# A change to a kernel

A Trainium2 kernel in raw Bass. Each change is traced through the code before it is run; then its result is given, and at the end why.

## The inputs

The reference program's inputs, by name, type and shape:

~~~text
x: float32 [2, 1024, 256]
ctx_1024: float32 [2, 77, 256]
mask_Bx1xS2_if1: int32 [2, 1, 77]
L0_attn_w_attn: float32 [256, 768]
L0_attn_b_attn: float32 [768]
L0_attn_w_proj: float32 [256, 256]
L0_attn_b_proj: float32 [256]
L0_xattn_Wq: float32 [256, 256]
L0_xattn_bq: float32 [256]
L0_xattn_Wk: float32 [256, 256]
L0_xattn_bk: float32 [256]
L0_xattn_Wv: float32 [256, 256]
L0_xattn_bv: float32 [256]
L0_xattn_Wo: float32 [256, 256]
L0_xattn_bo: float32 [256]
L0_ffn_centroids: float32 [8, 256]
L0_ffn_ln_g: float32 [8, 256]
L0_ffn_ln_b: float32 [8, 256]
L0_ffn_w1: float32 [8, 1024, 256]
L0_ffn_b1: float32 [8, 1024]
L0_ffn_w2: float32 [8, 256, 1024]
L0_ffn_b2: float32 [8, 256]
L1_attn_W_qkv: float32 [256, 3072]
L1_attn_b_qkv: float32 [3072]
L1_attn_W_out: float32 [1024, 256]
L1_attn_b_out: float32 [256]
L1_xattn_w_q: float32 [256, 256]
L1_xattn_b_q: float32 [256]
L1_xattn_w_k: float32 [256, 256]
L1_xattn_b_k: float32 [256]
L1_xattn_w_v: float32 [256, 256]
L1_xattn_b_v: float32 [256]
L1_xattn_w_o: float32 [256, 256]
L1_xattn_b_o: float32 [256]
L1_ffn_ln1_w: float32 [256]
L1_ffn_ln2_w: float32 [256]
L1_ffn_wq: float32 [256, 256]
L1_ffn_wk: float32 [256, 256]
L1_ffn_wv: float32 [256, 256]
L1_ffn_wo: float32 [256, 256]
L1_ffn_gate_w: float32 [8, 256]
L1_ffn_w1: float32 [8, 512, 256]
L1_ffn_w2: float32 [8, 256, 512]
L1_ffn_w3: float32 [8, 512, 256]
~~~

## The kernel

This version passes the check below. Parts that the changes do not touch are left out, as marked.

~~~python
import numpy as np
import concourse.bass as bass
from concourse import mybir
from contextlib import ExitStack
F32 = mybir.dt.float32
BF16 = mybir.dt.bfloat16
I32 = mybir.dt.int32
ALU = mybir.AluOpType
ACT = mybir.ActivationFunctionType
AX = mybir.AxisListType
B, S, D = 2, 1024, 256
T = B * S
P = 128
NT = T // P
KD = D // P
C = 256
NC = T // C
CT = C // P
SC = 77
HEADS = 16
E = 8
R = 256
# ... lines 23 to 51 left out
def wait(eng, sem, value):
    if not isinstance(value, int) or value > 0:
        eng.wait_ge(sem, value)
# ... lines 55 to 64 left out
    def sb(self, name, shape, dt=F32):
        return self.ctx.enter_context(self.nc.sbuf_tensor(f"{self.name}_{name}", shape, dt))
    def ps(self, name, shape, dt=F32):
        return self.ctx.enter_context(self.nc.psum_tensor(f"{self.name}_{name}", shape, dt))
    def sem(self, name):
        self.sems.append(self.nc.alloc_semaphore(name=f"{self.name}_{name}"))
        return self.sems[-1]
    def block(self):
        return self.nc.Block()
def setup_stage(nc, G, x):
    with Stage(nc, "init") as st:
# ... lines 76 to 78 left out
        with st.block() as block:
            @block.sync
            def _(sp):
                sp.dma_start(G["X"][:], x.rearrange("(t p) d -> p t d", p=P)).then_inc(loaded, 16)
                sp.wait_ge(loaded, 16)
            @block.gpsimd
            def _(pool):
# ... lines 86 to 91 left out
                def select(t, view, pattern, base, mult, op, fill):
                    pool.affine_select(out=view, in_=view, compare_op=op, fill=fill, base=base,
                                       pattern=pattern, channel_multiplier=mult).then_inc(shaped, 1)
# ... lines 95 to 107 left out
def token_stage(nc, G, tag, *, norm, attn=None, resid=None, units=(), rope=False, wide=None,
# ... lines 109 to 112 left out
    n_units = len(units)
# ... lines 114 to 118 left out
    SETS = [list(range(s, min(s + 4, n_units))) for s in range(0, n_units, 4)]
    NS = len(SETS)
    USET = len(SETS[0]) if SETS else 0
# ... lines 122 to 125 left out
    with Stage(nc, tag) as st:
# ... lines 127 to 138 left out
        if rope:
            cos = st.sb("cos", [P, T])
            sin = st.sb("sin", [P, T])
            t1 = st.sb("t1", [P, 4, C])
            t2 = st.sb("t2", [P, 4, C])
# ... lines 144 to 150 left out
        if NS:
            fo = [st.sb(f"f{p}", [P, USET, C]) for p in range(2)]
        if NS and wide is None:
            rr = [st.sb(f"r{p}", [P, USET, C]) for p in range(2)]
            parts = [st.sb(f"parts{p}", [P, USET, 3, C], BF16) for p in range(2)]
        HPG = v_cols // hd if wv is not None else 0
        if HPG:
            vst = [st.sb(f"v{p}", [P, CT, HPG, hd + 1]) for p in range(2)]
        psY = [st.ps(f"psY{p}", [P, CT, D]) for p in range(2)]
        psX = [st.ps(f"psX{p}", [P, CT, KD, P]) for p in range(2)]
        psP = [st.ps(f"psP{p}", [P, 512]) for p in range(RP)]
        w_ld, o_ld = st.sem("weights_loaded"), [st.sem(f"attn_loaded{p}") for p in range(2)]
        y_ready, y_free = st.sem("y_ready"), st.sem("y_free")
# ... lines 164 to 170 stand in the diff
        kept = st.sem("kept")
        loads = []
        if attn:
            loads += [(wo[:], attn[1].rearrange("(k p) n -> p k n", p=P))]
# ... lines 175 to 190 left out
        if rope:
            loads += [(cos[:], G["cos"]), (sin[:], G["sin"])]
        n_loads = 16 * len(loads)
        def set_buffer(piece, s):
            c, p, r = piece
            return (p, r) if NS == 1 else (s % 2, c * (NS // 2) + s // 2)
        def stores(piece, s):
            c, p, r = piece
            b = set_buffer(piece, s)[0]
            if wide is not None:
                dst = wide[SETS[s][0] * P:(SETS[s][-1] + 1) * P, bass.ds(c * C, C)]
# ... lines 202 to 208 left out
        store_per_use = n_store[0] if SETS else 0
        assert all(n == store_per_use for n in n_store)
        def store(eng, piece):
            c, p, r = piece
            for s in range(NS):
                b = set_buffer(piece, s)[0]
                if wide is not None:
                    eng.wait_ge(act_free, c * n_units + SETS[s][-1] + 1)
                else:
                    eng.wait_ge(parts_ready, c * NS + s + 1)
                for dst, src in stores(piece, s):
                    eng.dma_start(dst, src).then_inc(f_out[b], 16)
            if wv is not None:
                eng.wait_ge(dve_free, (c + 1) * sum(dve_frees))
                for t in range(CT):
                    dst = (outs[:, :, bass.ds(c * CT + t, 1), :].rearrange("g p t x -> p g (t x)") if wide is not None
# ... lines 225 to 228 left out
        def all_stored(eng):
            for p in range(2):
                if NS:
                    eng.wait_ge(f_out[p], (NC // 2 if NS == 1 else NC * NS // 2) * store_per_use)
                if wv is not None:
                    eng.wait_ge(v_out[p], NC // 2 * 16 * CT)
        with st.block() as block:
            @block.sync
            def _(sp):
                for dst, src in loads:
                    sp.dma_start(dst, src).then_inc(w_ld, 16)
                def step(front, back):
                    if front and attn:
                        c, p, r = front
                        wait(sp, y_ready, c - 1)
                        if narrow:
                            view = attn[0].rearrange("(k e) o f t -> e k o f t", e=2)
# ... lines 246 to 265 left out
            def _(pe):
# ... lines 267 to 273 left out
                def step(first, front, back):
                    if first and attn:
# ... lines 276 to 279 left out
                        wait(pe, y_free, c - 1)
                        for t in range(CT):
                            for k in range(kf):
                                mm = pe.matmul(psY[p][:, t, :], ot[p][:, k, t * P:(t + 1) * P], wo[:, k, :],
                                               start=(k == 0), stop=(k == kf - 1))
                        mm.then_inc(y_ready, 1)
                    if back:
# ... lines 287 to 298 left out
                        for n, job in enumerate(jobs[:NU]):
# ... lines 300 to 302 left out
                            for k in range(KD):
                                if job[0] == "f":
                                    m = job[1]
                                    mm = pe.matmul(psP[slot][:, 0:C], wfs[:, k, m * P:(m + 1) * P], xT[p][:, k, :],
                                                   start=(k == 0), stop=(k == KD - 1))
                                elif wv is not None:
                                    w = min(512, v_cols)
                                    _, t, v = job
                                    mm = pe.matmul(psP[slot][:, 0:w], xT[p][:, k, t * P:(t + 1) * P],
                                                   wvs[:, k, v * w:(v + 1) * w], start=(k == 0), stop=(k == KD - 1))
                                else:
                                    t = job[1]
                                    mm = pe.matmul(psP[slot][:, 0:E], xT[p][:, k, t * P:(t + 1) * P], wg[:, k, :],
                                                   start=(k == 0), stop=(k == KD - 1))
                            mm.then_inc(pu_ready, 1)
                    if front:
                        c, p, r = front
                        pe.wait_ge(xn_ready, c + 1)
                        wait(pe, xT_ready, c - 1)
                        for t in range(CT):
                            for k in range(KD):
                                mm = pe.transpose(psX[p][:, t, k, :], xn[p][:, t, k * P:(k + 1) * P], G["ident"][:])
                        mm.then_inc(turned, 1)
                in_stages(pe, NC, step)
            @block.scalar
            def _(act):
                def step(front, back):
# ... lines 330 to 335 left out
                    if back:
# ... lines 337 to 339 left out
                        for s in range(NS):
                            b, uses = set_buffer(back, s)
                            us = SETS[s]
                            if not rope:
                                wait(act, f_out[b], uses * store_per_use)
                                for i, u in enumerate(us):
                                    act.wait_ge(pu_ready, c * NU + u + 1)
                                    slot = (p * NU + u) % RP
# ... lines 348 to 362 stand in the diff
                        wait(act, pu_ready, (c - 1) * NU)
                        if fscale is None:
                            act.activation(xT[p][:].rearrange("p k (t q) -> p t k q", q=P), psX[p][:], ACT.Copy
                                           ).then_inc(xT_ready, 1)
                        else:
                            act.activation(xT[p][:, 0, :].rearrange("p (t q) -> p t q", q=P), psX[p][:, :, 0, :],
                                           ACT.Copy, scale=fsc[:, 0:1])
                            act.activation(xT[p][:, 1, :].rearrange("p (t q) -> p t q", q=P), psX[p][:, :, 1, :],
                                           ACT.Copy, scale=fsc[:, 1:2]).then_inc(xT_ready, 1)
                two_halves(act, NC, step)
            @block.vector
            def _(dve):
                if HPG:
                    for p in range(2):
                        dve.memset(vst[p][:, :, :, hd:hd + 1], 1.0)
                dve.wait_ge(w_ld, n_loads)
                dve.drain()
                def moments(src, c, q, rms):
                    for t in range(CT):
                        dve.bn_stats(stats[:, t, :], src(t))
                    dve.drain()
                    for t in range(CT):
                        ins = dve.bn_aggr(mv[:, t, :], stats[:, t, :])
                    if rms:
                        dve.drain()
                        dve.tensor_tensor(ms[:, :, 0:1], mv[:, :, 0:1], mv[:, :, 0:1], ALU.mult)
                        dve.drain()
# ... lines 390 to 393 left out
                    dve.drain()
                def step(front, back):
                    if front:
# ... lines 397 to 399 left out
                        if attn:
                            dve.wait_ge(y_ready, c + 1)
                            dve.tensor_tensor(rows, psY[p][:], rows, ALU.add).then_inc(y_free, 1)
                            if attn[2] is not None:
                                dve.drain()
                                dve.tensor_tensor(rows, rows, bo[:], ALU.add)
                            dve.drain()
                        keep = None
                        moments(row, c, 0, norm == "rms")
                        wait(dve, turned, c - 1)
# ... lines 410 to 417 left out
                        elif norm == "rms":
                            dve.drain()
                            dve.tensor_tensor(xn[p][:], xn[p][:], ln2s[:], ALU.mult).then_inc(xn_ready, 1)
                            dve.drain()
                            dve.tensor_copy(G["Z"][:, bass.ds(c * CT, CT), :], xn[p][:])
                        elif norm == "ln_ln":
                            ins.then_inc(xn_ready, 1)
                            dve.drain()
                            dve.tensor_copy(G["Y"][:, bass.ds(c * CT, CT), :], xn[p][:])
                            moments(lambda t: xn[p][:, t, :], c, 1, False)
                            for t in range(CT):
                                dve.tensor_scalar(G["Z"][:, bass.ds(c * CT + t, 1), :], xn[p][:, t:t + 1, :],
                                                  mv[:, t, 0:1], rs[:, t, :], ALU.subtract, ALU.mult)
                        elif norm == "ln_rms":
                            dve.drain()
                            dve.tensor_copy(G["Y"][:, bass.ds(c * CT, CT), :], xn[p][:])
                            moments(lambda t: xn[p][:, t, :], c, 1, True)
                            for t in range(CT):
                                ins = dve.tensor_scalar(xn[p][:, t, :], xn[p][:, t, :], rs[:, t, :], None, ALU.mult)
                            ins.then_inc(xn_ready, 1)
                        dve.drain()
                    if back:
                        c, p, r = back
                        for s in range(NS):
                            b, uses = set_buffer(back, s)
                            if rope:
                                for i, u in enumerate(SETS[s]):
                                    for k, (tt, tab) in enumerate(((t1, cos), (t2, sin))):
                                        n = 2 * u + k
                                        dve.wait_ge(pu_ready, c * NU + n + 1)
                                        slot = (p * NU + n) % RP
                                        m = u + k * n_units
                                        dve.scalar_tensor_tensor(tt[:, i, :], psP[slot][:, 0:C], bfs[:, m:m + 1],
# ... lines 451 to 464 stand in the diff
                            wait(dve, v_out[p], r * 16 * CT)
                        if n_rows_units:
                            for t in range(CT):
                                for v in range(v_parts):
                                    n = n_units + n_rot + t * v_parts + v
                                    dve.wait_ge(pu_ready, c * NU + n + 1)
                                    slot = (p * NU + n) % RP
                                    if wv is not None:
                                        w = min(512, v_cols)
                                        hp = w // hd
                                        out = vst[p][:, t, v * hp:(v + 1) * hp, 0:hd]
                                        src = psP[slot][:, 0:w].rearrange("p (h r) -> p h r", r=hd)
                                        if bv is not None:
                                            dve.tensor_tensor(out, src, bvs[:, v * w:(v + 1) * w].rearrange(
                                                "p (h r) -> p h r", r=hd), ALU.add).then_inc(dve_free, 1)
# ... lines 480 to 485 left out
                        dve.drain()
                two_halves(dve, NC, step)
def context_stage(nc, G, tag, ctxT, wk, bk, wv, bv, mask, k_out, v_out, mask_out):
    W = B * SC
    with Stage(nc, tag) as st:
# ... lines 491 to 493 left out
        parts = st.sb("parts", [P, KD, 3, W], BF16)
# ... lines 495 to 503 left out
        with st.block() as block:
            @block.sync
            def _(sp):
# ... lines 507 to 510 left out
                sp.dma_start(bvs[:], bv.partition_broadcast(SC)).then_inc(loaded, 16)
# ... lines 512 to 514 left out
                for hg in range(HEADS // 4):
                    at = hg % 2 * 64
                    for b in range(B):
                        sp.dma_start(k_out[:, hg, b].rearrange("i f s -> f i s"),
                                     parts[at:at + 64, hg // 2, :, b * SC:(b + 1) * SC]).then_inc(stored, 16)
# ... lines 520 to 528 left out
            def _(pe):
# ... lines 530 to 534 left out
                for b in range(B):
                    for k in range(KD):
                        mm = pe.matmul(psV[b][0:SC, 0:D], cT[:, k, b * SC:(b + 1) * SC], wvs[:, k, :],
                                       start=(k == 0), stop=(k == KD - 1))
                mm.then_inc(ready, 1)
            @block.vector
            def _(dve):
                dve.memset(v[:, :, :, 16:17], 1.0)
                dve.wait_ge(loaded, 16 * (n - 1))
                if mask is not None:
                    dve.tensor_scalar(mf[:], mi[:], 0.0, None, ALU.not_equal)
                    dve.drain()
# ... lines 547 to 551 left out
                for m in range(KD):
                    dve.tensor_scalar(f[:, m, :], psK[m][:, 0:W], bks[:, m:m + 1], None, ALU.add)
                    if mask is not None:
                        dve.drain()
                        dve.tensor_tensor(f[:, m, :], f[:, m, :], mf[:], ALU.mult)
                dve.drain()
                dve.tensor_copy(parts[:, :, 0, :], f[:])
                dve.drain()
                dve.tensor_tensor(r[:], f[:], parts[:, :, 0, :], ALU.subtract)
                dve.drain()
                dve.tensor_copy(parts[:, :, 1, :], r[:])
                dve.drain()
# ... lines 564 to 567 left out
                dve.drain()
# ... lines 569 to 575 left out
def attention_stage(nc, G, tag, *, q, k, v, o, causal=False, cross=False, mask=None, sums=None):
    H, hd = 4, 16
    n_groups = (HEADS // H) * B
    KT = [(0, SC)] if cross else [(i * P, P) for i in range(S // P)]
    NK = SC if cross else S
    QT = S // P
    scale = float(hd) ** -0.5
# ... lines 583 to 585 left out
    units1 = [(None, h) for h in range(H)] if cross else [(t, h) for t in range(QT) for h in range(H)]
    NS = len(units1)
    ugs = [(qh, i, max(0, k0 - 512 * qh) if causal else 0) for qh in range(2) for i, (k0, _) in enumerate(KT)
           if not causal or k0 < 512 * (qh + 1)]
    NUG, NST = len(ugs), len(ugs) * H
    HALF = [ug[0] for ug in ugs].index(1) * H
    RING = 3
    VC = H * (hd + 1)
    VT = 1 if cross else QT
    n_turns = 1 if cross else 2
    TR = H * QT // n_turns
    if not cross:
        due = spread([(t + 1) * P if causal else S for t, _ in units1],
                     [512 - ugs[u // H][2] for u in range(NST)], 0)
        INVERT_AT = NS // 2 if causal else NS // 4
    with Stage(nc, tag) as st:
        qs = [st.sb(f"qs{p}", [P, 2, H, 512], BF16) for p in range(3)]
# ... lines 603 to 609 stand in the diff
        if sums is not None:
            sm, inv = st.sb("sums", [P, H * S // P]), st.sb("inverses", [P, H * S // P])
        mx = st.sb("mx", [P, 2, H, QT // 2])
        neg = st.sb("neg", [TR, P])
        nres = st.sb("nres", [TR, P])
        nparts = [[st.sb(f"nparts{p}{w}", [TR, 3, P], BF16) for w in range(n_turns)] for p in range(3)]
        ps1 = [st.ps(f"rows{p}", [P, S]) for p in range(2)]
        ps2 = [st.ps(f"cols{p}", [P, 512]) for p in range(2)]
        psO = st.ps("out", [P, S])
        ld = [st.sem(f"loaded{p}") for p in range(3)]
        mld = [[st.sem(f"max_placed{p}{w}") for w in range(n_turns)] for p in range(3)]
        if sums is not None:
            sums_out, sums_in = st.sem("sums_out"), st.sem("sums_in")
# ... lines 623 to 625 left out
        s_ready, s_free = st.sem("rows_ready"), st.sem("rows_free")
        mt_ready, mt_done, neg_ready = st.sem("max_turned"), st.sem("max_read"), st.sem("neg_ready")
        st_ready, ex_done, pv_done = st.sem("cols_ready"), st.sem("exp_done"), st.sem("pv_done")
        o_copied, lb_ready = st.sem("out_copied"), st.sem("sums_ready")
        rec_done, o_done = st.sem("sums_inverted"), st.sem("out_done")
        stored = [st.sem(f"stored{p}") for p in range(3)]
        n_ld = 2 * len(Q_PARTS) + (mask is not None) + 1
        with st.block() as block:
            @block.sync
            def _(sp):
                def load(p, g):
                    for i in range(len(Q_PARTS)):
# ... lines 638 to 641 left out
                        if cross:
# ... lines 643 to 649 left out
                    if cross:
                        yield (vs[p][0:SC, 0].rearrange("p h x -> p (h x)"),
                               v.rearrange("g b p x -> (g b) p x")[bass.ds(g, 1)].rearrange("o p x -> p (o x)"))
                    else:
                        yield (vs[p][:].rearrange("p (a t) h x -> p a (t h x)", a=2),
# ... lines 655 to 661 stand in the diff
                    sp.dma_start(sums[1, p].rearrange("(p x) -> p x", p=P), inv[:]).then_inc(inv_out, 16)
                    sp.wait_ge(inv_out, 16 * (g + 1))
                    wait(sp, o_done, g)
                    for h in range(H):
                        sp.dma_start(rec[32 * h:32 * h + hd, :], sums[1, p, h * S:(h + 1) * S].partition_broadcast(hd)
                                     ).then_inc(inv_in, 16)
                def place(piece, w):
                    g, p, r = piece
                    sp.wait_ge(neg_ready, n_turns * g + w + 1)
                    for i in range(3):
                        dst = qs[p][K1 + i:K1 + i + 1]
                        dst = dst if n_turns == 1 else dst[:, w:w + 1]
                        sp.dma_start(dst.rearrange("p a h (t q) -> p (a h t) q", q=P),
                                     nparts[p][w][:, i, :]).then_inc(mld[p][w], 16)
                def step(front, back):
# ... lines 677 to 679 left out
                    if front:
                        g, p, r = front
                        wait(sp, pv_done, (g - 2) * NUG)
                        for dst, src in load(p, g):
                            sp.dma_start(dst, src).then_inc(ld[p], 16)
# ... lines 685 to 687 left out
                    if back:
# ... lines 689 to 692 left out
                        if sums is not None and not first:
                            exchange(back[0] - 1, (back[1] + 2) % 3)
                in_thirds(sp, n_groups, step)
                if sums is not None:
                    exchange(n_groups - 1, (n_groups - 1) % 3)
            @block.gpsimd
            def _(pool):
                for p in (1, 2):
                    pool.memset(ks[p][base:K2], 1.0)
                    pool.drain()
                    if mask is not None:
                        pool.memset(qs[p][base:K2], 1.0)
                        pool.drain()
                if sums is not None:
                    pool.memset(rec[:], 0.0)
                    pool.drain()
                pool.memset(pool_tick[:], 0.0).then_inc(ones_set[1], 1)
                def step(front, back):
                    if back:
                        g, p, r = back
                        if sums is not None:
                            pool.wait_ge(inv_in, 16 * H * (g + 1))
# ... lines 715 to 721 stand in the diff
                                           .rearrange("a f t -> f a t"),
                                           on[p][32 * h:32 * h + 16, :].rearrange("f (a t) -> f a t", a=2)
                                           ).then_inc(stored[p], 16)
                in_thirds(pool, n_groups, step)
                for p in range(3):
                    pool.wait_ge(stored[p], (n_groups - p + 2) // 3 * H * 16)
            @block.tensor
            def _(pe):
# ... lines 730 to 739 stand in the diff
                    else:
                        wait(pe, s_free, g * NS - 1)
                    if n_turns == 2 and s == NS // 2 + 1:
                        pe.wait_ge(mt_done, n_turns * g + 1)
                    if cross:
                        for t in range(QT):
                            at = 512 * (t // 4) + SC * (t % 4)
                            mm = pe.matmul(dst[:, at:at + SC], qs[p][0:K1, t // 4, h, t % 4 * P:(t % 4 + 1) * P],
                                           ks[p][0:K1, h, :], start=True, stop=True)
                    else:
                        n = (t + 1) * P if causal else S
                        for a in range(0, n, 512):
                            b = min(n, a + 512)
                            diag = causal and b == n
                            mm = pe.matmul(dst[:, a:b], qs[p][0:K1, t // 4, h, t % 4 * P:(t % 4 + 1) * P],
                                           ks[p][0:K1, a // 512, h, 0:b - a], start=True, stop=not diag)
                            if diag:
                                mm = pe.matmul(dst[:, n - P:n], G["identb"][:], G["maskS"][:], start=False, stop=True)
                    mm.then_inc(s_ready, 1)
                def rows_units(front, first, last):
                    for s in range(first, last):
                        rows_unit(front, s)
                        if n_turns == 2 and s == NS // 2:
                            turn_max(front, 0)
                def turn_max(front, w):
                    g = front[0]
                    pe.wait_ge(s_free, g * NS + (w + 1) * NS // n_turns)
                    part = (mx[:] if n_turns == 1 else mx[:, w:w + 1]).rearrange("p a h t -> p (a h t)")
                    pe.transpose(ps1[1][0:TR, 0:P], part, G["ident"][:]).then_inc(mt_ready, 1)
                def cols_unit(back, u):
# ... lines 770 to 773 left out
                    dst = ps2[u % 2]
# ... lines 775 to 779 left out
                    keys = ks[p][0:K2, h, :] if cross else ks[p][0:K2, k0 // 512, h, k0 % 512:k0 % 512 + rows]
                    mm = pe.matmul(dst[0:rows, 0:512 - c0], keys,
                                   qs[p][0:K2, qh, h, c0:512], start=True, stop=not diag)
                    if diag:
                        mm = pe.matmul(dst[:, 0:P], G["identb"][:], G["maskT"][:], start=False, stop=True)
                    mm.then_inc(st_ready, 1)
                def values_unit(back, ug, part=None):
# ... lines 787 to 790 left out
                    if part != 1:
                        pe.wait_ge(ex_done, g * NST + (ug + 1) * H)
                        if ug == 0:
                            wait(pe, o_copied, g)
                    whole = part is None or i == 0
                    mid = (c0 + 512) // 2
                    a, b = (c0, 512) if whole else ((c0, mid) if part == 0 else (mid, 512))
                    if not (part == 1 and whole):
                        for h in range(H):
                            mm = pe.matmul(psO[32 * h:32 * h + hd + 1, 512 * qh + a:512 * qh + b],
                                           vs[p][0:rows, i, h, :], pr[ug % RING][0:rows, h, a:b],
# ... lines 802 to 811 stand in the diff
                        pe.wait_ge(ld[front[1]], 16 * n_ld * (front[2] + 1))
                        rows_units(front, 0, NS)
                    if not back:
                        turn_max(front, n_turns - 1)
                        pe.wait_ge(ones_set[0], 1)
# ... lines 817 to 821 left out
                    s = 0
                    for u in range(NST):
                        cols_unit(back, u)
                        if cross:
                            if u == H - 1:
# ... lines 827 to 833 stand in the diff
                        if u % 2 and u >= H:
                            values_unit(back, u // H - 1, u % H // 2)
                        if front and due[u] > s:
                            if s == 0:
                                pe.wait_ge(ld[front[1]], 16 * n_ld * (front[2] + 1))
                            rows_units(front, s, due[u])
                            s = due[u]
                    values_unit(back, NUG - 1)
# ... lines 842 to 848 stand in the diff
                def step(front, back):
                    if not back:
                        return
                    g, p, r = back
                    for u in range(NST):
                        ug, h = u // H, u % H
                        qh, i, c0 = ugs[ug]
                        rows = KT[i][1]
                        act.wait_ge(st_ready, g * NST + u + 1)
                        if h == 0 and ug >= RING:
                            act.wait_ge(pv_done, g * NUG + ug - RING + 1)
# ... lines 860 to 867 stand in the diff
                dve.memset(ks[0][base:K2], 1.0)
                if mask is not None:
                    dve.memset(qs[0][base:K2], 1.0)
                dve.drain()
                dve.memset(G["tick"][:], 0.0).then_inc(ones_set[0], 1)
                dve.memset(psO[:], 0.0).then_inc(out_zeroed, 1)
                def invert_sums(g):
                    if sums is not None:
                        dve.wait_ge(sums_in, 16 * (g + 1))
                        wait(dve, inv_out, 16 * g)
                        dve.reciprocal(inv[:], sm[:]).then_inc(rec_done, 1)
                        return
                    dve.wait_ge(lb_ready, g + 1)
                    wait(dve, o_done, g)
                    dve.reciprocal(rec[:], ps1[0][:]).then_inc(rec_done, 1)
                def negate_max(front, w):
                    g, p, r = front
                    wait(dve, mld[p][w], 16 * 3 * r)
                    dve.wait_ge(mt_ready, n_turns * g + w + 1)
                    dve.tensor_scalar(neg[:], ps1[1][0:TR, 0:P], -1.0, None, ALU.mult).then_inc(mt_done, 1)
                    dve.drain()
                    parts = nparts[p][w]
                    dve.tensor_copy(parts[:, 0, :], neg[:])
                    dve.drain()
                    dve.tensor_tensor(nres[:], neg[:], parts[:, 0, :], ALU.subtract)
                    dve.drain()
                    dve.tensor_copy(parts[:, 1, :], nres[:])
                    dve.drain()
                    dve.tensor_tensor(parts[:, 2, :], nres[:], parts[:, 1, :], ALU.subtract).then_inc(neg_ready, 1)
                def maxima(front, invert=None):
                    g, p, r = front
                    for s, (t, h) in enumerate(units1):
                        if invert is not None and s == INVERT_AT:
# ... lines 901 to 913 stand in the diff
                def step(front, back):
                    later = back and (not isinstance(back[0], int) or back[0] > 0)
                    if front and cross:
                        maxima(front)
                        if later:
                            invert_sums(back[0] - 1)
                    elif front:
# ... lines 921 to 925 left out
def wide_attention_stage(nc, G, tag, *, q, k, v, o):
    hd = 64
    n_groups = HEADS * B
    QT = S // P
    scale = float(hd) ** -0.5
    NS = QT
    NST = 2 * QT
    RING = 8
# ... lines 934 to 936 left out
    due = [min(NS, max(0, -(-NS * (u + 1 - FIRST_ROWS) // (LAST_ROWS - FIRST_ROWS)))) for u in range(NST)]
    TURN = LAST_ROWS + 1
    with Stage(nc, tag) as st:
# ... lines 940 to 944 left out
        sums = [st.sb(f"sums{h}", [P, 512]) for h in range(2)]
        osb = st.sb("osb", [P, 512])
        rec = st.sb("rec", [P, 512])
        on = [st.sb(f"on{p}", [P, 512]) for p in range(2)]
        mx = st.sb("mx", [P, QT])
        neg = [st.sb(f"neg{p}", [QT, P]) for p in range(2)]
        ps1 = [st.ps(f"rows{p}", [P, S]) for p in range(2)]
        ps2 = [st.ps(f"cols{p}", [P, 512]) for p in range(2)]
        psO = st.ps("out", [P, 512])
# ... lines 954 to 958 left out
        s_ready, s_free = st.sem("rows_ready"), st.sem("rows_free")
# ... lines 960 to 962 left out
        o_copied, rec_done, o_done = st.sem("out_copied"), st.sem("sums_inverted"), st.sem("out_done")
        stored = [st.sem(f"stored{p}") for p in range(2)]
        n_ld = 2
        with st.block() as block:
            @block.sync
            def _(sp):
                sp.wait_ge(ones_set, 1)
                def step(front, back):
                    if front:
                        g, p, r = front
                        feats, cols = bass.ds(r * 64, 64), slice(p * S, (p + 1) * S)
                        wait(sp, st_ready, (g - 1) * NST)
                        sp.dma_start(kf[p][0:64, :], k[feats, cols]).then_inc(ld[p], 16)
                        sp.dma_start(qf[p][0:64, :], q[feats, cols]).then_inc(ld[p], 16)
                        wait(sp, pv_done, (g - 1) * QT)
# ... lines 978 to 985 left out
            def _(pool):
                def step(front, back):
                    if back:
                        g, p, r = back
                        for u in range(2, NST):
                            i, h = u // 2, u % 2
                            if i == 1:
                                wait(pool, lb_ready, g)
                            elif h == 0:
                                pool.drain()
                            pool.wait_ge(ex_done, g * NST + u + 1)
                            pool.tensor_tensor(sums[h][:], pr[h][:] if i == 1 else sums[h][:], pr[u % RING][:],
                                               ALU.add).then_inc(added, 1)
# ... lines 999 to 1002 left out
                def store(g, p, r):
                    pool.wait_ge(o_done, g + 1)
                    for h in range(2):
                        pool.dma_start(o[bass.ds(r * 64, 64), p * S + 512 * h:p * S + 512 * (h + 1)],
                                       on[p][64 * h:64 * (h + 1), :]).then_inc(stored[p], 16)
# ... lines 1008 to 1011 left out
            def _(pe):
                pe.wait_ge(ones_set, 1)
                def rows_unit(front, s):
# ... lines 1015 to 1017 left out
                    if s >= 2:
                        pe.wait_ge(s_free, g * NS + s - 1)
                    elif s == 1:
                        wait(pe, neg_ready, g)
                    else:
                        wait(pe, s_free, g * NS - 1)
                    for a in range(0, S, 512):
                        mm = pe.matmul(ps1[s % 2][:, a:a + 512], qs[:, s * P:(s + 1) * P], ks[:, a:a + 512],
                                       start=True, stop=True)
                    mm.then_inc(s_ready, 1)
                def turn_max(front):
                    pe.wait_ge(s_free, (front[0] + 1) * NS)
                    pe.transpose(ps1[1][0:QT, 0:P], mx[:], G["ident"][:]).then_inc(mt_ready, 1)
# ... lines 1031 to 1037 left out
                def values_unit(back, i):
                    g, p, r = back
                    pe.wait_ge(ex_done, g * NST + 2 * i + 2)
                    if i == 0:
                        pe.wait_ge(vld[p], 16 * (r + 1))
                        wait(pe, o_copied, g)
                    for h in range(2):
                        mm = pe.matmul(psO[64 * h:64 * (h + 1), :], vs[p][:, i, 0:hd], pr[(2 * i + h) % RING][:],
                                       start=(i == 0), stop=(i == QT - 1))
                    mm.then_inc(pv_done, 1)
                def spread_sums(g):
                    pe.wait_ge(added, (g + 1) * NADD)
                    wait(pe, rec_done, g)
                    for h in range(2):
                        mm = pe.matmul(psL[64 * h:64 * (h + 1), :], G["ones"][:, 0:64], sums[h][:],
                                       start=True, stop=True)
                    mm.then_inc(lb_ready, 1)
# ... lines 1055 to 1155 left out
        psB, psT_ = st.ps("before", [P, KN * E]), st.ps("totals", [P, KN * E])
# ... lines 1157 to 1249 left out
def expert_stage(nc, G, tag, K, sorted_rows, results, table, *, F, w1, w2, w3=None, b1=None, b2=None, g=None, b=None):
# ... lines 1251 to 1255 left out
    with Stage(nc, tag) as st:
# ... lines 1257 to 1277 left out
        with st.block() as block:
# ... lines 1279 to 1309 left out
            def _(pe):
                def step(front, back):
                    if back:
                        j, p, r = back
                        pe.wait_ge(xT_ready, j + 1)
                        for n in range(UP):
# ... lines 1316 to 1319 left out
                            for k in range(KD):
                                mm = pe.matmul(psU[n % 4][:, 0:R], ws[p][:, k, m * P:(m + 1) * P], xT[p][:, k, :],
# ... lines 1322 to 1325 left out
                        for t in range(RT):
                            for m in range(NF):
                                mm = pe.matmul(psD[p][:, t, :], h[p][:, m, t * P:(t + 1) * P], w2s[p][:, m, :],
# ... lines 1329 to 1386 left out
def combine_stage(nc, G, tag, K, results, place, weight, add, out=None):
# ... lines 1388 to 1390 left out
        X = G["X"]
# ... lines 1392 to 1420 left out
    G = {"cos": A["cos"], "sin": A["sin"]}
# ... lines 1422 to 1482 left out
    hd = D // HEADS
# ... lines 1484 to 1532 left out
~~~

## The check

Each version is built for the chip and then run in the instruction-level simulator with its race detector on. The run must end, and the outputs must be finite and agree with the reference within bounds. A version can fail by a data race, a semaphore race, a deadlock, NaN or inf, wrong values, a read of memory that it has not written, or a refusal by the build. The simulator fills memory that was never written with NaN and refuses most reads of bytes that still belong to an earlier tile.

## Change 1, to the kernel above

~~~diff
--- before.py
+++ after.py
@@ -164,7 +164,6 @@
         var_ready, sd_ready = st.sem("var_ready"), st.sem("sd_ready")
         xn_ready, turned, xT_ready = st.sem("xn_ready"), st.sem("turned"), st.sem("xT_ready")
         pu_ready, act_free, dve_free = st.sem("proj_ready"), st.sem("proj_free_act"), st.sem("proj_free_dve")
-        f_ready, h_ready, r_ready, m_ready = st.sem("f_ready"), st.sem("h_ready"), st.sem("r_ready"), st.sem("m_ready")
         parts_ready = st.sem("parts_ready")
         f_out = [st.sem(f"f_stored{p}") for p in range(2)]
         v_out = [st.sem(f"v_stored{p}") for p in range(2)]
@@ -348,15 +347,6 @@
                                     bias = bfs[:, u:u + 1] if bf is not None else 0.0
                                     act.activation(fo[b][:, i, :], psP[slot][:, 0:C], ACT.Identity if bf is not None
                                                    else ACT.Copy, bias=bias).then_inc(act_free, 1)
-                                if wide is not None:
-                                    continue
-                                act.drain()
-                            else:
-                                act.wait_ge(f_ready, c * NS + s + 1)
-                                wait(act, f_out[b], uses * store_per_use)
-                            act.activation(parts[b][:, :, 0, :], fo[b][:], ACT.Copy).then_inc(h_ready, 1)
-                            act.wait_ge(r_ready, c * NS + s + 1)
-                            act.activation(parts[b][:, :, 1, :], rr[b][:], ACT.Copy).then_inc(m_ready, 1)
                     if front:
                         c, p, r = front
                         act.wait_ge(turned, c + 1)
@@ -451,14 +441,19 @@
                                                                  tab[:, bass.ds(c * C, C)], ALU.add, ALU.mult
                                                                  ).then_inc(dve_free, 1)
                                 dve.drain()
-                                wait(dve, h_ready, c - 1)
-                                dve.tensor_tensor(fo[b][:], t1[:], t2[:], ALU.add).then_inc(f_ready, 1)
+                                dve.tensor_tensor(fo[b][:], t1[:], t2[:], ALU.add)
+                                dve.drain()
                             if wide is not None:
                                 continue
-                            dve.wait_ge(h_ready, c * NS + s + 1)
-                            dve.tensor_tensor(rr[b][:], fo[b][:], parts[b][:, :, 0, :], ALU.subtract
-                                              ).then_inc(r_ready, 1)
-                            dve.wait_ge(m_ready, c * NS + s + 1)
+                            wait(dve, f_out[b], uses * store_per_use)
+                            if not rope:
+                                dve.wait_ge(act_free, c * n_units + SETS[s][-1] + 1)
+                            dve.tensor_copy(parts[b][:, :, 0, :], fo[b][:])
+                            dve.drain()
+                            dve.tensor_tensor(rr[b][:], fo[b][:], parts[b][:, :, 0, :], ALU.subtract)
+                            dve.drain()
+                            dve.tensor_copy(parts[b][:, :, 1, :], rr[b][:])
+                            dve.drain()
                             dve.tensor_tensor(parts[b][:, :, 2, :], rr[b][:], parts[b][:, :, 1, :], ALU.subtract
                                               ).then_inc(parts_ready, 1)
                         if wv is not None:
@@ -603,7 +598,7 @@
         ks = [st.sb(f"ks{p}", [P, H, SC] if cross else [P, 2, H, 512], BF16) for p in range(3)]
         vs = [st.sb(f"vs{p}", [P, VT, H, hd + 1]) for p in range(3)]
         pr = [st.sb(f"probs{r}", [P, H, 512]) for r in range(RING)]
-        osb = st.sb("osb", [P, S])
+        osb = [st.sb(f"osb{p}", [P, S]) for p in range(3)]
         pool_tick = st.sb("pool_tick", [1, 1])
         rec = st.sb("rec", [P, S])
         on = [st.sb(f"on{p}", [P, S]) for p in range(3)]
@@ -655,7 +650,7 @@
                                v.rearrange("g o p t x -> (g o) p (t x)")[bass.ds(2 * g, 2)].rearrange("a p x -> p a x"))
                 def exchange(g, p):
                     sp.wait_ge(o_copied, g + 1)
-                    sp.dma_start(sums[0, p].rearrange("(h t) -> h t", h=H), osb[hd:P:32, :]).then_inc(sums_out, 16)
+                    sp.dma_start(sums[0, p].rearrange("(h t) -> h t", h=H), osb[p][hd:P:32, :]).then_inc(sums_out, 16)
                     sp.wait_ge(sums_out, 16 * (g + 1))
                     sp.dma_start(sm[:], sums[0, p].rearrange("(p x) -> p x", p=P)).then_inc(sums_in, 16)
                     sp.wait_ge(rec_done, g + 1)
@@ -715,7 +710,7 @@
                         else:
                             pool.wait_ge(rec_done, g + 1)
                         wait(pool, stored[p], r * H * 16)
-                        pool.tensor_tensor(on[p][:], osb[:], rec[:], ALU.mult).then_inc(o_done, 1)
+                        pool.tensor_tensor(on[p][:], osb[p][:], rec[:], ALU.mult).then_inc(o_done, 1)
                         pool.wait_ge(o_done, g + 1)
                         for h in range(H):
                             pool.dma_start(o.rearrange("g o f t -> (g o) f t")[bass.ds(2 * g, 2), 16 * h:16 * h + 16]
@@ -730,10 +725,10 @@
                 def rows_unit(front, s):
                     g, p, r = front
                     t, h = units1[s]
-                    dst = ps1[s % 2]
+                    dst = ps1[(s + cross) % 2]
                     if s >= 2:
                         pe.wait_ge(s_free, g * NS + s - 1)
-                    elif s == 1:
+                    elif (s + cross) % 2:
                         wait(pe, mt_done, n_turns * g)
                     elif cross:
                         wait(pe, rec_done, g - 2)
@@ -802,10 +797,11 @@
                                            start=(i == 0), stop=last and (whole or part == 1))
                         if whole or part == 1:
                             mm.then_inc(pv_done, 1)
-                def spread_sums(g):
+                def spread_sums(g, p):
+                    wait(pe, rec_done, g)
                     pe.wait_ge(o_copied, g + 1)
                     for a in range(0, S, 512):
-                        mm = pe.matmul(ps1[0][:, a:a + 512], G["sel16"][:], osb[:, a:a + 512], start=True, stop=True)
+                        mm = pe.matmul(ps1[0][:, a:a + 512], G["sel16"][:], osb[p][:, a:a + 512], start=True, stop=True)
                     mm.then_inc(lb_ready, 1)
                 def step(front, back):
                     if front and (cross or not back):
@@ -827,7 +823,7 @@
                                 if front:
                                     turn_max(front, 0)
                                 if later:
-                                    spread_sums(g - 1)
+                                    spread_sums(g - 1, (back[1] + 2) % 3)
                             if u % H == H - 1 and u >= H:
                                 values_unit(back, u // H - 1)
                             continue
@@ -842,7 +838,7 @@
                     if front and not cross:
                         turn_max(front, 1)
                     if not front and cross:
-                        spread_sums(g)
+                        spread_sums(g, back[1])
                 in_thirds(pe, n_groups, step)
             @block.scalar
             def _(act):
@@ -860,8 +856,8 @@
                         act.activation(pr[ug % RING][0:rows, h, c0:512], ps2[u % 2][0:rows, 0:512 - c0], ACT.Exp,
                                        scale=scale).then_inc(ex_done, 1)
                     act.wait_ge(pv_done, (g + 1) * NUG)
-                    wait(act, o_done, g)
-                    act.activation(osb[:], psO[:], ACT.Copy).then_inc(o_copied, 1)
+                    wait(act, o_done, g - 1)
+                    act.activation(osb[p][:], psO[:], ACT.Copy).then_inc(o_copied, 1)
                 in_thirds(act, n_groups, step)
             @block.vector
             def _(dve):
@@ -901,13 +897,13 @@
                             invert_sums(invert)
                         dve.wait_ge(s_ready, g * NS + s + 1)
                         if cross:
-                            view = ps1[s % 2][:].rearrange("p (a n) -> p a n", a=2)[:, :, 0:4 * SC]
+                            view = ps1[(s + cross) % 2][:].rearrange("p (a n) -> p a n", a=2)[:, :, 0:4 * SC]
                             dve.tensor_reduce(mx[:, :, h, :], view.rearrange("p a (b n) -> p a b n", b=4), AX.X,
                                               ALU.max).then_inc(s_free, 1)
                         else:
                             n = (t + 1) * P if causal else S
                             at = mx[:, t // 4, h, t % 4:t % 4 + 1]
-                            dve.tensor_reduce(at, ps1[s % 2][:, 0:n], AX.X, ALU.max).then_inc(s_free, 1)
+                            dve.tensor_reduce(at, ps1[(s + cross) % 2][:, 0:n], AX.X, ALU.max).then_inc(s_free, 1)
                         if n_turns == 2 and s == NS // 2:
                             negate_max(front, 0)
                     negate_max(front, n_turns - 1)
~~~

### Trace

1. Hunks in the diff's order.
- `token_stage`: semaphores `f_ready`, `h_ready`, `r_ready`, `m_ready` are dropped.
- `token_stage` ACT: the two copies into `parts` and their waits go. ACT keeps only the per-unit write of `fo` when not `rope`.
- `token_stage` DVE: it now does the whole split, with drains, a wait on `f_out[b]`, and a wait on `act_free` when not `rope`.
- `attention_stage`: `osb` becomes three [P, S] tiles.
- `exchange` and the Pool multiply read `osb[p]`.
- `rows_unit`: `ps1[(s + cross) % 2]`, so in the cross case s=0 goes to `ps1[1]`. The waits are re-keyed.
- `spread_sums(g, p)`: a new wait on `rec_done`, and it reads `osb[p]`. Two calls pass p.
- ACT: `wait(act, o_done, g - 1)` replaces `g`, and the write goes to `osb[p]`.
- DVE `maxima`: reads the matching `ps1`.

2. Are waits on the four dropped semaphores left over? The printed ones were ACT's `f_ready` and `r_ready`, and DVE's `h_ready` (twice) and `m_ready`. All five are gone. Lines 480 to 485 and the other omitted lines are not printed, so nothing is claimed of them.

3. Non-rope, `wide is None`. ACT waits `f_out[b] >= uses * store_per_use`, writes `fo[b][:, i, :]` per unit and increments `act_free`. DVE waits `act_free >= c * n_units + SETS[s][-1] + 1`. With n_units=4, NS=1: c=0 waits 4, c=1 waits 8, the last (c=7, from NC = 2048/256 = 8) waits 32. ACT adds four per piece, so those are the counts after the set's last unit. With n_units=8, NS=2: c=0 gives 4 and 8, c=1 gives 12 and 16. The increments sit on the activations themselves and ACT is strict FIFO, so the last increment covers the earlier units.

4. Can ACT overwrite `fo[b]` while DVE still reads it? ACT's next use of b waits for the earlier uses' stores on `f_out[b]`. A store is issued only after `eng.wait_ge(parts_ready, c * NS + s + 1)`, and DVE increments `parts_ready` on its last subtract, behind the drained copy and the first subtract that read `fo`. The chain closes through the store's completion.

5. Can DVE overwrite `parts[b]` during a store? `wait(dve, f_out[b], uses * store_per_use)` stands before the first `tensor_copy` into `parts`. For NS=1, p=0: use 0 waits nothing, use 1 waits one use's worth, use 3 waits three. Increments of the next use cannot come early, because they need the `parts_ready` that DVE gives afterwards; in the non-rope case ACT's own wait also precedes the `act_free` that releases DVE. So neither wait can be met by a later store.

6. Same-engine hazards on DVE. The Trainium skill's VectorE page warns that the per-op pipeline flush does not make a read-after-write safe, so each link needs something explicit. The `fo` add is followed by `dve.drain()`; copy into part 0, drain; `rr`, drain; copy into part 1, drain; part 2. Each reader has a drain before it. `rr[b]` is rewritten after an intervening set or the step's closing drain. In the rope case the `t1`/`t2` writes drain before the add, and the add drains before the next set's writes. `fo` in rope is now touched by DVE alone, so the vanished `wait(dve, h_ready, c - 1)` guards nothing.

7. Operands: `tensor_copy` from fp32 SBUF to bf16 SBUF is an ordinary cast, and the shapes [P, USET, C] are those ACT used. Could the engines block each other? ACT waits for `pu_ready` and old stores, DVE for ACT and old stores, and no ACT wait now depends on the current split. No new cycle appears.

8. `osb[p]` in ACT, after `pv_done >= (g + 1) * NUG` and `o_done >= g - 1`. g=0 and g=1 wait nothing and use tiles 0 and 1. g=2 waits 1 and uses tile 2. g=3 waits 2 and reuses tile 0, so groups 0 and 1 are through Pool. With 8 groups the last, g=7, waits 6 and uses tile 1, last held by group 4. Pool's read of g-3 is done. The `exchange` DMA read of g-3 precedes `sums_out`, `sums_in`, `rec_done`, `inv_in`, then that group's `o_done`. PE's read in cross precedes `lb_ready`, `rec_done`, `o_done`. All readers are covered.

9. Slot numbers. `exchange(back[0] - 1, (back[1] + 2) % 3)` and `spread_sums(g - 1, (back[1] + 2) % 3)`: back=4 has p=1, giving slot 0 = 3 % 3. The final call passes `back[1]` for g itself. Pool's p is that of its own g. Every tile read was written whole by ACT under the same index, after `o_copied >= g + 1`, or behind `rec_done` or `inv_in`.

10. The relaxed `o_done` wait lets `o_copied(g)` fire before Pool finishes group g-1. What leaned on it? `rec` in cross: `wait(dve, o_done, g)` remains before the reciprocal. `rec` with sums: `wait(sp, o_done, g)` remains before the broadcasts. `sm`: SP waited `rec_done` of the previous group before issuing the next. `inv`: `wait(dve, inv_out, 16 * g)`. `psO`: PE waits `o_copied >= g` before ug 0. What is left is `ps1[0]` under `spread_sums`, taken next.

11. Cross, PE order in the step with front F, back F-1: rows of F, cols 0 to 3, `turn_max(F)`, `spread_sums(F-2)`. NS=4, n_turns=1.
- s=0, `ps1[1]`: the `elif (s + cross) % 2` is 1, wait `mt_done >= F`. The previous tenant is the turned maxima of F-1, read by `negate_max`, which increments `mt_done`. Closed.
- s=1, `ps1[0]`: `rec_done >= F - 2`. Previous tenants are unit 3 of F-1, whose `s_free` was waited in `turn_max(F-1)`, and `spread_sums(F-3)`, whose reciprocal is the (F-2)th. Exact.
- s=2 waits `s_free >= 4F + 1` (unit 0, same `ps1[1]`); s=3 waits `4F + 2` (unit 1, `ps1[0]`).
DVE's view uses the same `(s + cross) % 2`.

12. `spread_sums(G)` writes `ps1[0]` after `rec_done >= G`. With a front, unit 3's read is over by `turn_max`. In the last step, n=8: `spread_sums(6)` waits 6 (groups 0 to 5 inverted), `spread_sums(7)` waits 7, so the reciprocal of 6 has read `ps1[0]` before it is rewritten. This replaces the order formerly carried by `o_copied`.

13. Can the new wait hang? `spread_sums(6)` needs the invert of 5, issued by DVE after `maxima(7)`, whose `s_ready` comes from rows already issued by PE. `spread_sums(7)` needs the invert of 6, which needs `lb_ready >= 7` from `spread_sums(6)`, just issued, and `o_done >= 6`. In a middle step, F=4, rows s=1 need `rec_done >= 2`, given in the step with F=3 by `invert_sums(1)`. The last inverts lie in lines 921 to 925, not printed.

14. The self-attention case has `cross` False: the index and branches reduce to `s % 2` and `s == 1`. Indexing with `s + cross` stays an int. Loop values: `g - 2` on the front already occurs, so `g - 1` on the back is no smaller.

15. Space: `osb` grows from 4 to 12 KiB. Stage tiles: `qs` 24, `ks` 24, `vs` about 6.4, `pr` 24, `osb` 12, `rec` 4, `on` 12, `nparts` 4.5, small ones about 2, near 113 KiB. The `G` tiles are not all printed; `X`, `Y`, `Z` at 16 KiB each bring it to about 161, well under roughly 208.

16. Weighing. No fault was met. The riskiest new access is PE's write of `ps1[0]` in `spread_sums` while the previous group's reciprocal may read it; `wait(pe, rec_done, g)` closes it. Next is ACT's earlier write of `osb[p]`, closed by three tiles and `o_done >= g - 1`. The forecast is a pass, with the remainder resting on unprinted lines.

Verdict before the run: it passes the check (chance of passing: 88 in 100).

### Result

The version passed the check.

## Why change 1 passed

A near version failed with a data race:

~~~text
PsumBankConflict: PSUM bank conflict (core 0): PE WRITE(a1_rows0) and the earlier DVE READ(a1_rows0) both use PSUM bank 0, partitions 0-31, and nothing orders them: the earlier instruction is DVE instruction #703 and engine PE is only synchronized with DVE instructions through #702.
Prior Instruction I-6967 : DVE Reciprocal wait:S[a1_out_done]>=R[DVE_tmp_6856] out=[dt.float32@a1_rec_set:[[1024, 128], [1, 1024]]] in=[dt.float32@a1_rows0_set:[[1024, 128], [1, 1024]]]  update:S[a1_sums_inverted]++1
[cut]
~~~

From that version to this one (the hunks that bear on the fault; 3 others are left out):

~~~diff
--- before.py
+++ after.py
@@ -804,4 +799,5 @@
                             mm.then_inc(pv_done, 1)
                 def spread_sums(g, p):
+                    wait(pe, rec_done, g)
                     pe.wait_ge(o_copied, g + 1)
                     for a in range(0, S, 512):
~~~

The riskiest place is `ps1[0]` in the cross case: `spread_sums` writes it and `dve.reciprocal(rec[:], ps1[0][:])` reads it. In the old code ACT's `wait(act, o_done, g)` put `o_copied` for group g behind Pool's work on group g-1, and so behind that group's reciprocal. PE's `o_copied` wait carried the order. With `o_done, g - 1` that reaches one group less far.

While a front exists, unit 1 of `rows_unit` waits `rec_done` at F-2 before `spread_sums(F-2)`, so the order still holds. The last step has no front. PE then issues `spread_sums(6)` with only `rec_done >= 5` seen, and `spread_sums(7)` after it. `wait(pe, rec_done, g)` supplies 6 and 7.

The near version lacks that line and failed on PE's write to `a1_rows0` against the DVE Reciprocal, synchronized only through the instruction before it. PE's own instruction is cut; likely it is `spread_sums` in the last step. The two versions also differ in the `token_stage` split, which touches neither buffer named. The deciding rule is the message's: nothing orders two engines in one PSUM bank. The Trainium skill's PSUM page adds that the chip does not arbitrate such a meeting; on a chip, not run.

The trace in hindsight. The forecast was right. Steps 10 to 12 decided it: the relaxed `o_done` wait left `ps1[0]` exposed, and step 12 followed it to the last step, where "`spread_sums(6)` waits 6 (groups 0 to 5 inverted)" and `spread_sums(7)` waits 7. With 8 groups both recount. 

Step 13 left the last inverts to lines 921 to 925, and step 2 left unprinted waits on the dropped semaphores open; the pass settles both for the simulator, as it does the partly unprinted space total of step 15. It settles nothing about the chip.

To carry over. When a buffer is multiplied and a wait relaxed by one group, list every other buffer whose order ran through that wait, here a PSUM tile, and test the last step, where the front's waits no longer help.
